# Node-match factors of the relational layers and their comparison row moved from SBUF into unused columns of a Finish PSUM bank

A Trainium2 kernel in raw Bass, reviewed for correctness before it was run.

## The reference

~~~python
import numpy as np
import jax
import jax.numpy as jnp
def _softmax(x, axis=-1):
    return jax.nn.softmax(x, axis=axis)
def _gelu(x):
    return jax.nn.gelu(x, approximate=True)
def _silu(x):
    return jax.nn.silu(x)
def _sigmoid(x):
    return jax.nn.sigmoid(x)
def _layernorm(x, axis=-1, eps=1e-05):
    m = jnp.mean(x, axis=axis, keepdims=True)
    v = jnp.var(x, axis=axis, keepdims=True)
    return (x - m) / jnp.sqrt(v + eps)
def _scatter_add(tgt, idx, src, axis=0):
    return tgt.at[idx].add(src)
def _segment_sum(src, seg, n):
    return jax.ops.segment_sum(src, seg, n)
kernel_name = 'mk_gnn_preln_d2_gnn_r32_084715'
def setup_inputs(seed: int=0):
    np.random.seed(seed)
    _w = jnp.asarray
    def _rec_inputs():
        import jax
        import jax.numpy as jnp
        _gk = jax.random.key(seed)
        x = -0.000202 + 1 * jax.random.normal(jax.random.fold_in(_gk, 1), (3125, 128), jnp.float32)
        src = jax.random.randint(jax.random.fold_in(_gk, 2), (100000,), 0, 3125, jnp.int32)
        dst = jax.random.randint(jax.random.fold_in(_gk, 3), (100000,), 0, 3125, jnp.int32)
        _o = jnp.argsort(dst, stable=True)
        src = src[_o]
        dst = dst[_o]
        edge_type_200 = jax.random.randint(jax.random.fold_in(_gk, 13), (100000,), 0, 200, jnp.int32)
        edge_weight1 = jax.random.uniform(jax.random.fold_in(_gk, 14), (100000, 1), jnp.float32, 0.0, 0.999998)
        return (x, src, dst, edge_type_200, edge_weight1)
    x, src, dst, edge_type_200, edge_weight1 = _rec_inputs()
    def _L0_gnn_setup():
        import jax, jax.numpy as jnp
        import numpy as np
        N, E, H, O, R, B = (50000, 18750, 128, 128, 200, 8)
        def _rel_layer(h, src, dst, etype, norm, V, comp, loop_w, bias, activation):
            c = comp[etype]
            num_bases, out_dim = (V.shape[0], V.shape[2])
            m = jnp.zeros((src.shape[0], out_dim), h.dtype)
            for b in range(num_bases):
                xb = h @ V[b]
                m = m + c[:, b, None] * xb[src]
            m = m * norm
            agg = jax.ops.segment_sum(m, dst, num_segments=h.shape[0])
            out = agg + bias + h @ loop_w
            return jax.nn.relu(out) if activation else out
        key = jax.random.key(seed)
        ks = jax.random.split(key, 13)
        s = 1.0 / np.sqrt(H).astype(np.float32)
        sb = 1.0 / np.sqrt(B).astype(np.float32)
        return {'feats': jax.random.normal(ks[0], (N, H), jnp.float32), 'src': jax.random.randint(ks[1], (E,), 0, N, jnp.int32), 'dst': jax.random.randint(ks[2], (E,), 0, N, jnp.int32), 'etype': jax.random.randint(ks[3], (E,), 0, R, jnp.int32), 'norm': jax.random.uniform(ks[4], (E, 1), jnp.float32), 'V1': jax.random.normal(ks[5], (B, H, H), jnp.float32) * s, 'comp1': jax.random.normal(ks[6], (R, B), jnp.float32) * sb, 'loop1': jax.random.normal(ks[7], (H, H), jnp.float32) * s, 'bias1': jnp.zeros((H,), jnp.float32), 'V2': jax.random.normal(ks[8], (B, H, O), jnp.float32) * s, 'comp2': jax.random.normal(ks[9], (R, B), jnp.float32) * sb, 'loop2': jax.random.normal(ks[10], (H, O), jnp.float32) * s, 'bias2': jnp.zeros((O,), jnp.float32)}
    _L0_gnn_all = _L0_gnn_setup()
    _L0_gnn_in = {k: v for k, v in _L0_gnn_all.items() if k in ('V1', 'comp1', 'loop1', 'bias1', 'V2', 'comp2', 'loop2', 'bias2')}
    del _L0_gnn_all
    def _L1_gnn_setup():
        import jax, jax.numpy as jnp
        import numpy as np
        N_NODES = 3125
        N_EDGES = 50000
        IN_DIM = 128
        HID_DIM = 128
        def _gcn_norm(edge_index, num_nodes):
            loops = jnp.arange(num_nodes, dtype=edge_index.dtype)
            src = jnp.concatenate([edge_index[0], loops])
            dst = jnp.concatenate([edge_index[1], loops])
            deg = jax.ops.segment_sum(jnp.ones_like(dst, dtype=jnp.float32), dst, num_segments=num_nodes)
            dinv = jnp.where(deg > 0, jax.lax.rsqrt(deg), 0.0)
            norm = dinv[src] * dinv[dst]
            return (src, dst, norm)
        def _gcn_conv(x, W, b, src, dst, norm, num_nodes):
            h = x @ W
            msg = h[src] * norm[:, None]
            out = jax.ops.segment_sum(msg, dst, num_segments=num_nodes)
            return out + b
        key = jax.random.key(seed)
        k_x, k_e, k_w1, k_w2 = jax.random.split(key, 4)
        x = jax.random.normal(k_x, (N_NODES, IN_DIM), dtype=jnp.float32)
        edge_index = jax.random.randint(k_e, (2, N_EDGES), 0, N_NODES, dtype=jnp.int64)
        s1 = 1.0 / np.sqrt(IN_DIM)
        s2 = 1.0 / np.sqrt(HID_DIM)
        W1 = jax.random.uniform(k_w1, (IN_DIM, HID_DIM), jnp.float32, -s1, s1)
        b1 = jnp.zeros((HID_DIM,), jnp.float32)
        W2 = jax.random.uniform(k_w2, (HID_DIM, HID_DIM), jnp.float32, -s2, s2)
        b2 = jnp.zeros((HID_DIM,), jnp.float32)
        return {'x': x, 'edge_index': edge_index, 'W1': W1, 'b1': b1, 'W2': W2, 'b2': b2}
    _L1_gnn_all = _L1_gnn_setup()
    _L1_gnn_in = {k: v for k, v in _L1_gnn_all.items() if k in ('W1', 'b1', 'W2', 'b2')}
    del _L1_gnn_all
    return {'x': x, 'src': src, 'dst': dst, 'edge_type_200': edge_type_200, 'edge_weight1': edge_weight1, 'L0_gnn_V1': _L0_gnn_in['V1'], 'L0_gnn_comp1': _L0_gnn_in['comp1'], 'L0_gnn_loop1': _L0_gnn_in['loop1'], 'L0_gnn_bias1': _L0_gnn_in['bias1'], 'L0_gnn_V2': _L0_gnn_in['V2'], 'L0_gnn_comp2': _L0_gnn_in['comp2'], 'L0_gnn_loop2': _L0_gnn_in['loop2'], 'L0_gnn_bias2': _L0_gnn_in['bias2'], 'L1_gnn_W1': _L1_gnn_in['W1'], 'L1_gnn_b1': _L1_gnn_in['b1'], 'L1_gnn_W2': _L1_gnn_in['W2'], 'L1_gnn_b2': _L1_gnn_in['b2']}
def reference(x, src, dst, edge_type_200, edge_weight1, L0_gnn_V1, L0_gnn_comp1, L0_gnn_loop1, L0_gnn_bias1, L0_gnn_V2, L0_gnn_comp2, L0_gnn_loop2, L0_gnn_bias2, L1_gnn_W1, L1_gnn_b1, L1_gnn_W2, L1_gnn_b2):
    import jax
    import jax.numpy as jnp
    def _L0_gnn_ref(feats, src, dst, etype, norm, V1, comp1, loop1, bias1, V2, comp2, loop2, bias2):
        import jax, jax.numpy as jnp
        import numpy as np
        N, E, H, O, R, B = (50000, 18750, 128, 128, 200, 8)
        def _rel_layer(h, src, dst, etype, norm, V, comp, loop_w, bias, activation):
            c = comp[etype]
            num_bases, out_dim = (V.shape[0], V.shape[2])
            m = jnp.zeros((src.shape[0], out_dim), h.dtype)
            for b in range(num_bases):
                xb = h @ V[b]
                m = m + c[:, b, None] * xb[src]
            m = m * norm
            agg = jax.ops.segment_sum(m, dst, num_segments=h.shape[0])
            out = agg + bias + h @ loop_w
            return jax.nn.relu(out) if activation else out
        h = _rel_layer(feats, src, dst, etype, norm, V1, comp1, loop1, bias1, True)
        h = _rel_layer(h, src, dst, etype, norm, V2, comp2, loop2, bias2, False)
        return h
    def _L1_gnn_ref(x, edge_index, W1, b1, W2, b2):
        import jax, jax.numpy as jnp
        import numpy as np
        N_NODES = 3125
        N_EDGES = 50000
        IN_DIM = 128
        HID_DIM = 128
        def _gcn_norm(edge_index, num_nodes):
            loops = jnp.arange(num_nodes, dtype=edge_index.dtype)
            src = jnp.concatenate([edge_index[0], loops])
            dst = jnp.concatenate([edge_index[1], loops])
            deg = jax.ops.segment_sum(jnp.ones_like(dst, dtype=jnp.float32), dst, num_segments=num_nodes)
            dinv = jnp.where(deg > 0, jax.lax.rsqrt(deg), 0.0)
            norm = dinv[src] * dinv[dst]
            return (src, dst, norm)
        def _gcn_conv(x, W, b, src, dst, norm, num_nodes):
            h = x @ W
            msg = h[src] * norm[:, None]
            out = jax.ops.segment_sum(msg, dst, num_segments=num_nodes)
            return out + b
        n = x.shape[0]
        src, dst, norm = _gcn_norm(edge_index, n)
        h = _gcn_conv(x, W1, b1, src, dst, norm, n)
        h = jax.nn.relu(h)
        return _gcn_conv(h, W2, b2, src, dst, norm, n)
    edge_index = jnp.stack([src, dst])
    h = jnp.maximum(_layernorm(x, axis=-1), 0.0)
    x = x + _L0_gnn_ref(h, src, dst, edge_type_200, edge_weight1, L0_gnn_V1, L0_gnn_comp1, L0_gnn_loop1, L0_gnn_bias1, L0_gnn_V2, L0_gnn_comp2, L0_gnn_loop2, L0_gnn_bias2)
    h = jnp.maximum(_layernorm(x, axis=-1), 0.0)
    x = x + _L1_gnn_ref(h, edge_index, L1_gnn_W1, L1_gnn_b1, L1_gnn_W2, L1_gnn_b2)
    return x
_drawn_inputs = setup_inputs
def setup_inputs(seed=0):
    import zlib
    import numpy as np
    out = dict(_drawn_inputs(seed))
    spreads = {'L0_gnn_bias1': (0.0, 0.1),
     'L0_gnn_bias2': (0.0, 0.483),
     'L1_gnn_b1': (0.0, 0.8),
     'L1_gnn_b2': (0.0, 0.439)}
    factors = {'L1_gnn_W1': 5.214, 'L1_gnn_W2': 3.276}
    for name, (base, spread) in spreads.items():
        noise = np.random.default_rng([zlib.crc32(name.encode()), seed]).standard_normal(out[name].shape)
        drawn = base * np.exp(spread * noise) if base else spread * noise
        out[name] = jnp.asarray(drawn.astype(out[name].dtype))
    for name, factor in factors.items():
        out[name] = (out[name] * factor).astype(out[name].dtype)
    return out
~~~

## The kernel before

This version passed the check below.

Parts that the change does not touch are left out, as marked.

~~~python
from contextlib import ExitStack
import concourse.bass as bass
import numpy as np
from concourse import mybir
ALU = mybir.AluOpType
ACT = mybir.ActivationFunctionType
AX = mybir.AxisListType
F32, F16, BF16, I32 = mybir.dt.float32, mybir.dt.float16, mybir.dt.bfloat16, mybir.dt.int32
P = 128
N, D, E, R, NB = 3125, 128, 100000, 200, 8
GROUPS = -(-N // P)
LAST_ROWS = N - (GROUPS - 1) * P
TILES = 784
GATHERED = -(-E // P)
RAW = 7
WIN = 16
WPG = P // WIN
WINDOWS = GROUPS * WPG
XG = 5
LATE = 18
EARLY_BLOCKS = LATE - 1
EARLY_PER_GROUP = 4
EARLY_SLABS = 24
SLOTS = 5
FIRST_SLOTS = 3
CARRIED_SLABS, CARRIED_BLOCKS = 2, 20
PARTS_BIAS = SLOTS - 2
FIRST_TILES = 16
LAST_WINDOWS = -(-LAST_ROWS // WIN)
SPAN = 6
CHUNK = 8
SLOTS_RING = 8
RING = SLOTS_RING * CHUNK
CHUNKS = TILES // CHUNK
WPC = 2
SRC_BLOCKS = GROUPS
AW = SRC_BLOCKS * WIN
ET = 8
ET_CHUNKS = TILES // ET
RH = R // 2
PAD_DST = 4000
EPS = 1e-5
def after(eng, sem, value):
    if isinstance(value, int) and value <= 0:
        return
    eng.wait_ge(sem, value)
def begun_early(g):
    return not isinstance(g, int) or g < EARLY_SLABS
def is_group(g, number):
    return isinstance(g, int) and g == number
class Chain:
    def __init__(self, eng, sem, base=0):
        self.eng, self.sem, self.at, self.count = eng, sem, base, 0
    def link(self, ins):
        self.at, self.count = self.at + 1, self.count + 1
        ins.then_inc(self.sem, 1)
        self.eng.wait_ge(self.sem, self.at)
def semaphore(nc, t, ctx, name):
    if t.second_branch and t.numbers:
        return ctx.enter_context(nc.semaphore(name, num=t.numbers.pop()))
    made = ctx.enter_context(nc.semaphore(name))
    if t.first_branch:
        t.numbers.append(made.num)
    return made
def flat(ap):
    return ap.rearrange("p a b -> p (a b)")
def one(ap, g):
    if isinstance(g, int):
        return ap[:, g, :]
    return ap[:, bass.ds(g, 1), :].rearrange("p a b -> p (a b)")
def prepare(nc, io, t):
    x, src, dst, norm = io["x"], io["src"], io["dst"], io["edge_weight1"]
    with ExitStack() as ctx:
        sb = lambda n, s, d: ctx.enter_context(nc.sbuf_tensor("pre_" + n, s, d))
        sem = lambda n: ctx.enter_context(nc.semaphore("pre_" + n))
# ... lines 76 to 82 left out
        win_lo, ring_lo = sb("win_lo", [P, WINDOWS], F32), sb("ring_lo", [P, WINDOWS], F32)
        kk = sb("kk", [P, SPAN], F32)
        before, begun = sb("before", [P, RAW, WINDOWS], BF16), sb("begun", [P, RAW, WINDOWS], BF16)
        first, count = sb("first", [P, WINDOWS], F32), sb("count", [P, WINDOWS], F32)
        r1, r2, wrong = sb("r1", [P, WINDOWS], F32), sb("r2", [P, WINDOWS], F32), sb("wrong", [P, WINDOWS], F32)
        bad, pos_f = sb("bad", [P, 1], F32), sb("pos_f", [P, WINDOWS, SPAN], F32)
        ones_bf = sb("ones_bf", [P, P], BF16)
        ia, fa = sb("ia", [P, TILES], I32), sb("fa", [P, TILES], F32)
        comp = sb("comp", [RH, 2, 2 * NB], F32)
        rest = sb("rest", [RH, 2, 2 * NB], F32)
        ps = lambda n: ctx.enter_context(nc.psum_tensor("pre_" + n, [P, 512], F32))
# ... lines 94 to 113 left out
        def _(sp):
# ... lines 115 to 118 left out
            sp.dma_start(t.X[0:LAST_ROWS, GROUPS - 1, :], x[(GROUPS - 1) * P:N, :]).then_inc(x_in[-1], 16)
            edge_loads(sp, raw_dst, dst, dst_in)
            h_rows = t.h1_dram.rearrange("(g p) d -> p g d", p=P)
            for c in range(GROUPS // XG):
# ... lines 123 to 134 left out
            for i, name in enumerate(("L1_gnn_b1", "L1_gnn_b2")):
                sp.dma_start(t.bias_all[i][:, :], io[name].rearrange("(a n) -> a n", a=1).to_broadcast([P, D])).then_inc(w_in, 16)
            sp.wait_ge(w_in, 10 * 16)
            sp.wait_ge(h_out, GROUPS // XG * 16)
        @block.scalar
        def _(act):
# ... lines 141 to 148 left out
            for c in range(GROUPS // XG):
                act.wait_ge(var_ready, c + 1)
                cols = rstd[:, c * XG:(c + 1) * XG]
                nc.scalar.activation(cols, cols, ACT.Sqrt).then_inc(sd_ready, 1)
                if c:
                    relu(c - 1)
            relu(GROUPS // XG - 1)
            for out, pair, done in ((t.dst, ps_dst, dst_t), (t.norm, ps_norm, norm_t)):
                act.wait_ge(done, 1)
                nc.scalar.activation(out[:, 0:4 * P], pair[0][:, :], ACT.Copy).then_inc(columns_kept, 1)
                nc.scalar.activation(out[:, 4 * P:TILES], pair[1][:, 0:TILES - 4 * P], ACT.Copy).then_inc(columns_kept, 1)
        @block.gpsimd
        def _(pool):
# ... lines 162 to 173 left out
            io_ = lambda out, pattern, base=0, cm=0: g.iota(out, pattern=pattern, base=base, channel_multiplier=cm,
                                                           allow_small_or_imprecise_dtypes=True).then_inc(consts_set, 1)
            io_(win_lo[:, :], [[WIN, WINDOWS]])
            io_(tile_lo[:, :], [[0, P]], cm=1)
            io_(tile_hi[:, :, :], [[P, RAW], [0, P]])
            io_(ring_lo[:, :], [[CHUNK, WINDOWS // WPC], [0, WPC]], base=-CHUNK)
            io_(kk[:, :], [[1, SPAN]])
            io_(t.neg_win[:, :], [[-WIN, WINDOWS]])
            io_(t.win512[:, :], [[512, WINDOWS]])
            io_(t.iota16[:, :], [[1, WIN]])
            io_(t.keys400[:, :], [[1, SRC_BLOCKS], [32, WIN]])
            io_(t.iota128[:, :], [[1, P]])
            io_(t.type_id[:, :], [[RH, 2]], cm=1)
# ... lines 187 to 218 left out
        def _(dve):
            v = nc.vector
            k = Chain(dve, ve)
            def finish_scale(c):
                cols = slice(c * XG, (c + 1) * XG)
                dve.wait_ge(sd_ready, c + 1)
                k.link(v.reciprocal(rstd[:, cols], rstd[:, cols]))
                v.scalar_tensor_tensor(out=shift[:, cols], in0=mv[:, cols, 0], scalar=-1.0, in1=rstd[:, cols],
                                       op0=ALU.mult, op1=ALU.mult).then_inc(scale_ready, 1)
            for c in range(GROUPS // XG):
# ... lines 229 to 247 left out
            wide = [P, RAW, WINDOWS]
            v.tensor_tensor(before[:, :, :], t_max[:, :].unsqueeze(2).to_broadcast(wide),
                            win_lo[:, :].unsqueeze(1).to_broadcast(wide), ALU.is_lt).then_inc(before_ready, 1)
            v.scalar_tensor_tensor(out=begun[:, :, :], in0=win_lo[:, :].unsqueeze(1).to_broadcast(wide), scalar=float(WIN),
                                   in1=t_min[:, :].unsqueeze(2).to_broadcast(wide), op0=ALU.add, op1=ALU.is_gt).then_inc(begun_ready, 1)
            dve.wait_ge(idx_table_ready, 1)
            k.link(v.tensor_single_scalar(ia[:, :], t.idx[:, :], 7, ALU.logical_shift_right))
            k.link(v.tensor_copy(fa[:, :], ia[:, :]))
            dve.wait_ge(columns_kept, 2)
            v.scalar_tensor_tensor(out=t.key[:, :], in0=t.dst[:, :], scalar=32.0, in1=fa[:, :], op0=ALU.mult, op1=ALU.add)
            k.link(v.tensor_single_scalar(ia[:, :], t.idx[:, :], P - 1, ALU.bitwise_and))
            k.link(v.tensor_copy(t.src_lo[:, :], ia[:, :]))
            dve.wait_ge(before_done, 1)
            k.link(v.tensor_scalar(first[:, :], ps_before[:, 0:WINDOWS], float(TILES - SPAN), None, ALU.min))
            k.link(v.tensor_tensor(pos_f[0:1, :, :], first[0:1, :].unsqueeze(2).to_broadcast([1, WINDOWS, SPAN]),
                                   kk[0:1, :].unsqueeze(1).to_broadcast([1, WINDOWS, SPAN]), ALU.add))
            k.link(v.tensor_copy(t.pos[:, :, :], pos_f[0:1, :, :]))
            k.link(v.tensor_single_scalar(t.pos[:, :, :], t.pos[:, :, :], RING - 1, ALU.bitwise_and))
# ... lines 266 to 273 left out
            k.link(v.tensor_tensor(wrong[:, :], wrong[:, :], r1[:, :], ALU.add))
            k.link(v.scalar_tensor_tensor(out=r1[:, :], in0=first[:, :], scalar=float(SPAN), in1=count[:, :],
                                          op0=ALU.add, op1=ALU.is_lt))
            k.link(v.tensor_tensor(wrong[:, :], wrong[:, :], r1[:, :], ALU.add))
            used = slice(0, (GROUPS - 1) * WPG + LAST_WINDOWS)
            k.link(v.tensor_tensor(r1[:, used], first[:, used], ring_lo[:, used], ALU.is_lt))
            k.link(v.scalar_tensor_tensor(out=r2[:, used], in0=first[:, used], scalar=float(SPAN - 3 * CHUNK), in1=ring_lo[:, used],
                                          op0=ALU.add, op1=ALU.is_gt))
            k.link(v.tensor_tensor(r1[:, used], r1[:, used], r2[:, used], ALU.add))
# ... lines 283 to 291 left out
class Coefficients:
    def __init__(self, nc, io, t, ctx, name):
        self.nc, self.io, self.t = nc, io, t
        sem = lambda n: semaphore(nc, t, ctx, f"{name}_{n}")
        self.etype = ctx.enter_context(nc.sbuf_tensor(f"{name}_types", [RH, 4, ET * P], I32))
        self.onehot = ctx.enter_context(nc.sbuf_tensor(f"{name}_onehot", [RH, 2, 2, ET * P], BF16))
        self.ps = ctx.enter_context(nc.psum_tensor(f"{name}_ps", [P, 512], F32))
        self.etype_in = [sem(f"types_in{s}") for s in range(4)]
        self.onehot_ready, self.product_done, self.coef_ready = sem("onehot_ready"), sem("product_done"), sem("coef_ready")
    def load(self, eng, m, s):
        after(eng, self.onehot_ready, m - 3)
        count = ET * P if not isinstance(m, int) else min(ET * P, E - m * ET * P)
        rows = self.io["edge_type_200"].rearrange("(a n) -> a n", a=1)
        eng.dma_start(self.etype[:, s, 0:count], rows[:, bass.ds(m * ET * P, count)].to_broadcast([RH, count]))\
           .then_inc(self.etype_in[s], 16)
    def make_onehot(self, eng, m, quarter_m, s):
# ... lines 308 to 323 left out
    def scale(self, eng, m):
        eng.wait_ge(self.product_done, m + 1)
        for l in range(2):
            ins = self.nc.vector.tensor_tensor(self.t.coef[l][:, bass.ds(m * ET, ET), :],
                                               self.ps[:, 0:ET * 2 * NB].rearrange("p (e l b) -> p l e b", l=2, b=NB)[:, l, :, :],
                                               self.t.norm[:, bass.ds(m * ET, ET)].unsqueeze(2).to_broadcast([P, ET, NB]), ALU.mult)
        ins.then_inc(self.coef_ready, 1)
class Finish:
    def __init__(self, nc, t, ctx, name, layer):
        self.nc, self.t, self.layer = nc, t, layer
        sb = lambda n, s, d: ctx.enter_context(nc.sbuf_tensor(f"{name}_{n}", s, d))
        sem = lambda n: semaphore(nc, t, ctx, f"{name}_{n}")
# ... lines 336 to 338 left out
        self.ps_h = ctx.enter_context(nc.psum_tensor(f"{name}_ps_h", [P, 512], F32))
        self.ps_o = ctx.enter_context(nc.psum_tensor(f"{name}_ps_o", [P, 512], F32))
# ... lines 341 to 355 left out
    def act_stage(self, act, g):
# ... lines 357 to 359 left out
        self.hold(act, self.turned, g + 1)
        self.nc.scalar.activation(self.hT[:, :], self.ps_h[:, 0:P], ACT.Copy).then_inc(self.hT_ready, 1)
    def pe_turn(self, pe, g):
        after(pe, self.hT_ready, g)
        pe.wait_ge(self.staged, g + 1)
        self.nc.tensor.transpose(self.ps_h[:, 0:P], self.h_stage[:, :], self.t.ident[:, :]).then_inc(self.turned, 1)
    def pe_out(self, pe, g):
        t, m = self.t, self.nc.tensor
# ... lines 368 to 374 left out
    def pe_turn_new(self, pe, g):
        pe.wait_ge(self.hn_ready, g + 1)
        self.nc.tensor.transpose(self.ps_h[:, P:2 * P], self.hn[:, :], self.t.ident[:, :]).then_inc(self.hn_turned, 1)
    def pe_w1(self, pe, g):
        pe.wait_ge(self.hnT_ready, g + 1)
# ... lines 380 to 390 left out
    def act_hnT(self, act, g):
        self.hold(act, self.w1_done, g)
        self.hold(act, self.hn_turned, g + 1)
        self.nc.scalar.activation(self.hnT[:, :], self.ps_h[:, P:2 * P], ACT.Copy).then_inc(self.hnT_ready, 1)
    def act_parts(self, act, g, rows_dram=None):
        t, s = self.t, self.nc.scalar
# ... lines 397 to 402 left out
            act.dma_start(rows_dram[bass.ds(g * P, P), :], one(t.HP[0], g)).then_inc(self.rows_out, 16)
    def dve_x(self, dve, g):
        t, v = self.t, self.nc.vector
        self.k = Chain(dve, self.chain, 8 * g)
        after(dve, self.xs_kept, g)
        dve.wait_ge(self.out_done, g + 1)
        v.tensor_tensor(self.xs[:, :], self.ps_o[:, 0:P], one(t.X, g), ALU.add).then_inc(self.xs_ready, 1)
        dve.wait_ge(self.xs_ready, g + 1)
        self.k.link(v.bn_stats(self.stats[:, :], self.xs[:, :]))
        dve.sem_inc(self.sem_passed, 1)
        self.k.link(v.bn_aggr(self.mv[:, :], self.stats[:, :]))
        v.tensor_scalar(self.roots[:, 0:1], self.mv[:, 1:2], EPS, None, ALU.add)
        v.tensor_scalar(self.roots[:, 1:2], t.deg[:, bass.ds(g, 1)], 1.0, None, ALU.add).then_inc(self.var_ready, 1)
    def dve_norm(self, dve, g):
        t, v, k = self.t, self.nc.vector, self.k
        dve.wait_ge(self.sd_ready, g + 1)
        k.link(v.reciprocal(self.roots[:, :], self.roots[:, :]))
        v.tensor_scalar(t.dinv[:, bass.ds(g, 1)], self.roots[:, 1:2], 1.0, None, ALU.mult)
        k.link(v.tensor_scalar(self.r[:, :], self.xs[:, :], self.mv[:, 0:1], self.roots[:, 0:1], ALU.subtract, ALU.mult))
        v.tensor_scalar(self.hn[:, :], self.r[:, :], 0.0, None, ALU.max).then_inc(self.hn_ready, 1)
    def dve_parts(self, dve, g):
        t, v, k = self.t, self.nc.vector, self.k
        after(dve, self.parts_kept, 2 * g)
        dve.wait_ge(self.w1_done, g + 1)
        k.link(v.tensor_scalar(self.hp[:, :], self.ps_o[:, P:2 * P], self.roots[:, 1:2], None, ALU.mult))
        split(v, k, self.hp, self.r, self.parts, self.parts_ready)
        assert k.count == 8
def split(v, k, whole, r, parts, done):
    k.link(v.tensor_scalar(parts[:, 0, :], whole[:, :], 1.0, None, ALU.mult))
    k.link(v.tensor_tensor(r[:, :], whole[:, :], parts[:, 0, :], ALU.subtract))
    k.link(v.tensor_scalar(parts[:, 1, :], r[:, :], 1.0, None, ALU.mult))
    v.tensor_tensor(parts[:, 2, :], r[:, :], parts[:, 1, :], ALU.subtract).then_inc(done, 1)
def relational_layer(nc, io, t, layer, rows_in, rows_out):
    name = f"rel{layer}"
    with ExitStack() as ctx:
        sb = lambda n, s, d: ctx.enter_context(nc.sbuf_tensor(f"{name}_{n}", s, d))
        sem = lambda n: semaphore(nc, t, ctx, f"{name}_{n}")
        ps = lambda n: ctx.enter_context(nc.psum_tensor(f"{name}_{n}", [P, 512], F32))
        idx = [sb(f"idx{i}", [P, n * CHUNK], I32) for i, n in enumerate((2, 2, 4))]
        match = [sb(f"match{i}", [P, SPAN, WIN], F32) for i in range(2)]
        C = [sb(f"C{i}", [P, SPAN, NB, WIN], F32) for i in range(2)]
        Z = [sb(f"Z{i}", [P, P], F32) for i in range(2)]
        fin = Finish(nc, t, ctx, name, layer)
        ps_z = [ps("ps_z0"), ps("ps_z1")]
        ps_t = ps("ps_t")
        idx_ready = sem("idx_ready")
        ring_even, ring_odd = t.first_in if layer == 0 else (sem("ring_even"), sem("ring_odd"))
        z_done, t_done = sem("z_done"), sem("t_done")
        match_ready, c_ready, z_ready, zt_ready = sem("match_ready"), sem("c_ready"), sem("z_ready"), sem("zt_ready")
        passed = sem("waits_passed")
        ring = t.ring
        M = [sb(f"M{i}", [P, SPAN, AW], BF16) for i in range(2)]
        lo = [sb(f"lo{i}", [P, SPAN, P], BF16) for i in range(2)]
        A = sb("A", [P, SRC_BLOCKS, P], F16)
        ps_a = [ps("ps_a0"), ps("ps_a1")]
        m_ready, a_done, a_kept = sem("m_ready"), sem("a_done"), sem("a_kept")
        deg_done, deg_kept, a_out = sem("deg_done"), sem("deg_kept"), sem("a_out")
        co = Coefficients(nc, io, t, ctx, name) if layer == 0 else None
        if layer == 1:
            early_sum, ps_early = sb("early_sum", [P, P], F32), ps("ps_early")
            early_in = [sem(f"early_in{s}") for s in range(FIRST_SLOTS)]
            early_done, early_kept = sem("early_done"), sem("early_kept")
            early_summed = sem("early_summed")
        block = ctx.enter_context(nc.Block())
        AHEAD = 6
        def hold(eng, s, value):
            if isinstance(value, int) and value <= 0:
                return
            eng.wait_ge(s, value)
            eng.sem_inc(passed, 1)
        def groups(eng, body):
            for g in range(4):
                body(g // 2, g % 2)
            end = LATE if layer else 20
            with eng.Fori(2, end // 2) as pair:
                for parity in range(2):
                    body(pair, parity)
            for g in range(end, GROUPS):
                body(g // 2, g % 2)
        def early_slab(g, i):
            if layer == 1 and is_group(g, GROUPS - 1):
                return EARLY_SLABS - 2 if i == 6 else None
            if layer == 0 or not isinstance(g, int) or g < LATE or i not in range(0, 2 * EARLY_PER_GROUP, 2):
# ... lines 486 to 556 left out
                    stage(0, SLOTS_RING)
                for i in range(c * CHUNK, (c + 1) * CHUNK):
                    g_.indirect_dma_start(ring[:, i, :], None, rows_in, bass.IndirectOffsetOnAxis(ap=t.idx[:, i:i + 1], axis=0))\
                      .then_inc(landed, 16)
            with pool.Fori(1, CHUNKS // SLOTS_RING) as m:
                for s in range(SLOTS_RING):
                    chunk(m, s)
            for s in range(CHUNKS % SLOTS_RING):
                chunk(CHUNKS // SLOTS_RING, s, is_end=True)
        if layer == 0:
            @block.sync
            def _(sp):
                for m in range(AHEAD):
                    co.load(sp, m, m % 4)
                def group(pair, parity):
                    first, count = chunks_next(pair, parity)
                    for i in range(count):
                        co.load(sp, first + i, (first + i) % 4 if isinstance(first, int) else i)
                groups(sp, group)
        else:
            @block.sync
            def _(sp):
                for n in range(EARLY_SLABS):
                    if n % 2:
                        sp.wait_ge(a_out, (n if n < 4 else n // 2 + 2) * 16 + 16)
                    after(sp, early_done, n - (FIRST_SLOTS - 1))
                    sp.dma_start(flat(t.slots[n % FIRST_SLOTS][:, 0:EARLY_BLOCKS, :]), t.A_dram[n, :, 0:EARLY_BLOCKS * P]).then_inc(early_in[n % FIRST_SLOTS], 16)
                sp.wait_ge(early_done, EARLY_SLABS)
                for s in range(FIRST_SLOTS):
                    sp.dma_start(flat(t.slots[s][:, EARLY_BLOCKS:, :]), t.A_dram[s, :, EARLY_BLOCKS * P:]).then_inc(t.a_in[s], 16)
        @block.vector
        def _(dve):
            v = nc.vector
            if layer == 0:
                for m in range(AHEAD):
                    co.make_onehot(dve, m, m // 4, m % 4)
                    if m:
                        co.scale(dve, m - 1)
                co.scale(dve, AHEAD - 1)
            regs = [dve.alloc_register(f"{name}_first{i}") for i in range(WPG)]
            slab_regs = [dve.alloc_register(f"{name}_slab_first{i}") for i in range(WPG)]
            def build_factors(j, bj, i, start):
                s = i % 2
                after(dve, a_done, bj - 1)
                for k in range(SPAN):
                    tile = bass.ds(start + k, 1)
                    v.tensor_scalar(M[s][:, k, :], t.keys400[:, :], t.win512[:, bass.ds(j, 1)], t.key[:, tile],
                                    ALU.add, ALU.is_equal)
                    ins = v.tensor_scalar(lo[s][:, k, :], t.iota128[:, :], t.src_lo[:, tile], None, ALU.is_equal)
                ins.then_inc(m_ready, 1)
            def match_nodes(j, i, start):
                s = i % 2
                tiles = bass.ds(start, SPAN)
                shape = [P, SPAN, WIN]
                v.scalar_tensor_tensor(out=match[s][:, :, :], in0=t.dst[:, tiles].unsqueeze(2).to_broadcast(shape),
                                       scalar=t.neg_win[:, bass.ds(j, 1)],
                                       in1=t.iota16[:, :].unsqueeze(1).to_broadcast(shape),
                                       op0=ALU.add, op1=ALU.is_equal).then_inc(match_ready, 1)
            def weigh(j, i, start):
                s, tiles = i % 2, bass.ds(start, SPAN)
                after(dve, z_done, j - 1)
                dve.wait_ge(match_ready, j + 1)
                shape = [P, SPAN, NB, WIN]
                v.tensor_tensor(C[s][:, :, :, :], match[s][:, :, :].unsqueeze(2).to_broadcast(shape),
                                t.coef[layer][:, tiles, :].unsqueeze(3).to_broadcast(shape), ALU.mult).then_inc(c_ready, 1)
            def keep_early(g, n):
                dve.wait_ge(early_done, n + 1)
                v.tensor_reduce(early_sum[:, :], ps_early[:, 0:3 * P].rearrange("p (c n) -> p n c", c=3), AX.X, ALU.add)\
                 .then_inc(early_summed, 1)
                dve.wait_ge(fin.parts_kept, 2 * (g - 1))
                dve.wait_ge(early_summed, 2 * n + 1)
                v.tensor_tensor(early_sum[:, :], early_sum[:, :], t.HP[0][:, n, :], ALU.add).then_inc(early_summed, 1)
                dve.wait_ge(early_summed, 2 * n + 2)
                v.scalar_tensor_tensor(out=t.HP[1][:, n, :], in0=early_sum[:, :], scalar=t.dinv[:, n:n + 1],
                                       in1=t.bias_all[0][:, :], op0=ALU.mult, op1=ALU.add).then_inc(early_kept, 1)
            def keep_deg(g, order):
                dve.wait_ge(deg_done, order + 1)
                v.tensor_scalar(t.deg[:, bass.ds(g, 1)], fin.ps_h[:, 2 * P:2 * P + 1], 1.0, None, ALU.mult).then_inc(deg_kept, 1)
            def finish(g, pair, parity, i):
                built = slab(pair, parity)
                if i == layer and completes(built):
                    keep_deg(built[0], built[1])
                if layer == 0:
                    return
                if i == 1:
                    fin.dve_x(dve, g)
                elif i == 3:
                    fin.dve_norm(dve, g)
                elif i == 7:
                    fin.dve_parts(dve, g)
            def group(pair, parity):
                g = pair * 2 + parity
                dve.load(regs, t.first[0:1, bass.ds(g * WPG, WPG)])
                starts = [dve.snap(r, min_val=0, max_val=TILES - SPAN) for r in regs]
                built = slab(pair, parity)
                if built:
                    dve.load(slab_regs[0:built[3]], t.first[0:1, bass.ds(built[0] * WPG + built[2], built[3])])
                    slab_starts = [dve.snap(r, min_val=0, max_val=TILES - SPAN) for r in slab_regs[0:built[3]]]
                made, chunks = chunks_next(pair, parity)
                if layer == 0:
                    dve.wait_ge(co.coef_ready, min(made, ET_CHUNKS) if isinstance(made, int) else made)
                for i in range(WPG):
                    n = chunk_made(chunks, i)
# ... lines 660 to 686 left out
        def _(pe):
            m_ = nc.tensor
            if layer == 0:
                for m in range(AHEAD):
                    co.multiply(pe, m, m % 2)
            regs = [pe.alloc_register(f"{name}_pos{i}") for i in range(SPAN)]
            def early(n):
                pe.wait_ge(fin.parts_kept, 2 * EARLY_BLOCKS)
# ... lines 695 to 705 left out
            def group(pair, parity):
# ... lines 707 to 710 left out
                for i in range(WPG):
                    if i < windows(g):
                        j, s = g * WPG + i, i % 2
                        pe.load(regs, t.pos[0:1, bass.ds(j, 1), 0:SPAN].rearrange("p a b -> p (a b)"))
                        at = [pe.snap(r, min_val=0, max_val=RING - 1) for r in regs]
                        if i % WPC == 0:
# ... lines 717 to 725 left out
                        pe.wait_ge(c_ready, j + 1)
                        for k in range(SPAN):
                            ins = m_.matmul(ps_z[s][:, 0:P], C[s][:, k, :, :].rearrange("p b w -> p (b w)"), one(ring, at[k]),
                                            start=(k == 0), stop=(k == SPAN - 1))
                        ins.then_inc(z_done, 1)
                    w = window_built(built, i)
                    if w is not None:
                        bj, s = built[1] * WPG + w, w % 2
                        after(pe, a_kept, bj - 1)
                        pe.wait_ge(m_ready, bj + 1)
                        for k in range(SPAN):
                            ins = m_.matmul(ps_a[s][:, 0:AW], lo[s][:, k, :], M[s][:, k, :], start=(k == 0), stop=(k == SPAN - 1))
                        ins.then_inc(a_done, 1)
                    made, chunks = chunks_next(pair, parity)
# ... lines 740 to 756 left out
                if completes(built):
                    pe.wait_ge(a_kept, (built[1] + 1) * WPG)
                    for b in range(SRC_BLOCKS):
                        ins = m_.matmul(fin.ps_h[:, 2 * P:2 * P + 1], A[:, b, :], t.ones16[:, 0:1],
                                        start=(b == 0), stop=(b == SRC_BLOCKS - 1))
                    ins.then_inc(deg_done, 1)
# ... lines 763 to 768 left out
        def _(act):
            s_ = nc.scalar
            def keep_zt(g, i):
                j = g * WPG + i
                hold(act, t_done, j + 1)
                if i == 0:
                    hold(act, fin.out_done, g)
                s_.activation(fin.ZT[:, :, i * WIN:(i + 1) * WIN],
                              ps_t[:, 0:P].rearrange("p (b w) -> p b w", b=NB), ACT.Copy).then_inc(zt_ready, 1)
            def finish(g, i):
# ... lines 779 to 786 left out
            def group(pair, parity):
# ... lines 788 to 790 left out
                for i in range(WPG):
# ... lines 792 to 797 left out
                    if w is not None:
# ... lines 799 to 801 left out
                        hold(act, a_done, built[1] * WPG + (w + 1))
                        s_.activation(A[:, :, w * WIN:(w + 1) * WIN],
                                      ps_a[w % 2][:, 0:AW].rearrange("p (b w) -> p b w", w=WIN), ACT.Copy).then_inc(a_kept, 1)
                    if 0 < i <= windows(g):
                        keep_zt(g, i - 1)
# ... lines 807 to 820 left out
def dense_layer(nc, t, layer, out):
    name = f"gcn{layer}"
    last = layer == 1
    with ExitStack() as ctx:
        sb = lambda n, s, d: ctx.enter_context(nc.sbuf_tensor(f"{name}_{n}", s, d))
        sem = lambda n: semaphore(nc, t, ctx, f"{name}_{n}")
        ps = lambda n: ctx.enter_context(nc.psum_tensor(f"{name}_{n}", [P, 512], F32))
        A = t.slots
# ... lines 829 to 939 left out
class DenseTail:
    def __init__(self, nc, t, ctx, name, last):
        self.nc, self.t, self.last = nc, t, last
        sem = lambda n: semaphore(nc, t, ctx, f"{name}_{n}")
        self.z_ready, self.passed = sem("z_ready"), sem("waits_passed")
        self.layer = 1 if last else 0
        if not last:
            sb = lambda n, s, d: ctx.enter_context(nc.sbuf_tensor(f"{name}_{n}", s, d))
            ps = lambda n: ctx.enter_context(nc.psum_tensor(f"{name}_{n}", [P, 512], F32))
# ... lines 949 to 1041 left out
class AnyOrder:
    def __init__(self, nc, t, ctx, name, rows_in):
        self.nc, self.t, self.rows_in, self.name = nc, t, rows_in, name
        sb = lambda n, s, d: ctx.enter_context(nc.sbuf_tensor(f"{name}_{n}", s, d))
        sem = lambda n: semaphore(nc, t, ctx, f"{name}_{n}")
        self.idx, self.rows = sb("idx", [P, 1], I32), sb("rows", [P, D], F32)
        self.match = sb("match", [P, P], F32)
        self.idx_ready, self.landed, self.done, self.passed = sem("idx_ready"), sem("landed"), sem("done"), sem("pool_waits_passed")
        self.match_ready, self.factor_ready, self.sum_ready = sem("match_ready"), sem("factor_ready"), sem("sum_ready")
# ... lines 1051 to 1068 left out
    def one_hot(self, dve, g, tile, n):
        dve.wait_ge(self.done, n + 1)
        self.nc.vector.tensor_scalar(self.match[:, :], self.t.iota128[:, :], self.t.group_lo[:, bass.ds(g, 1)],
                                     self.t.dst[:, bass.ds(tile, 1)], ALU.add, ALU.is_equal).then_inc(self.match_ready, 1)
        dve.wait_ge(self.match_ready, n + 1)
def any_order_relational(nc, t, layer, rows_in, rows_out):
    name = f"any_rel{layer}"
    with ExitStack() as ctx:
        ps = lambda n: ctx.enter_context(nc.psum_tensor(f"{name}_{n}", [P, 512], F32))
        C = ctx.enter_context(nc.sbuf_tensor(f"{name}_C", [P, NB, P], F32))
# ... lines 1079 to 1083 left out
        HB = NB // 2
# ... lines 1085 to 1088 left out
        def _(pe):
            m_ = nc.tensor
            pe.sem_inc(way.done, 1)
            with pe.Fori(0, GROUPS) as g:
                pe.wait_ge(fin.staged, g + 1)
                m_.transpose(fin.ps_h[:, 0:P], fin.h_stage[:, :], t.ident[:, :]).then_inc(fin.turned, 1)
                with pe.Fori(0, TILES) as tile:
                    n = g * TILES + tile
                    way.wait_rows(pe, tile, n)
                    pe.wait_ge(way.factor_ready, n + 1)
                    if layer == 0:
                        m_.matmul(ps_d[:, 0:1], way.match[:, :], t.ones[:, 0:1], start=True, stop=True)
                    for h in range(2):
                        ins = m_.matmul(ps_z[h][:, :], way.rows[:, :], C[:, h * HB:(h + 1) * HB, :].rearrange("p b n -> p (b n)"),
# ... lines 1103 to 1110 left out
        def _(act):
            with act.Fori(0, GROUPS) as g:
                nc.scalar.activation(fin.h_stage[:, :], one(t.H, g), ACT.Copy).then_inc(fin.staged, 1)
                fin.hold(act, fin.turned, g + 1)
                nc.scalar.activation(fin.hT[:, :], fin.ps_h[:, 0:P], ACT.Copy).then_inc(fin.hT_ready, 1)
                if layer == 0:
                    fin.act_relu(act, g, rows_out)
# ... lines 1118 to 1123 left out
        def _(dve):
# ... lines 1125 to 1128 left out
            with dve.Fori(0, GROUPS) as g:
# ... lines 1130 to 1132 left out
                with dve.Fori(0, TILES) as tile:
                    n = g * TILES + tile
                    way.one_hot(dve, g, tile, n)
                    shape = [P, NB, P]
                    v.tensor_tensor(C[:, :, :], way.match[:, :].unsqueeze(1).to_broadcast(shape),
                                    t.coef[layer][:, bass.ds(tile, 1), :].rearrange("p a b -> p (a b)").unsqueeze(2).to_broadcast(shape),
                                    ALU.mult).then_inc(way.factor_ready, 1)
                    dve.wait_ge(way.done, n + 2)
# ... lines 1141 to 1153 left out
def any_order_gcn(nc, t, layer, rows_in, rows_out, out):
    name = f"any_gcn{layer}"
    last = layer == 1
    with ExitStack() as ctx:
        z = ctx.enter_context(nc.sbuf_tensor(f"{name}_z", [P, P], F32))
        ps_g = ctx.enter_context(nc.psum_tensor(f"{name}_ps_g", [P, 512], F32))
        tail = DenseTail(nc, t, ctx, name, last)
        way = AnyOrder(nc, t, ctx, name, rows_in)
        chain, stored = semaphore(nc, t, ctx, f"{name}_chain"), semaphore(nc, t, ctx, f"{name}_stored")
# ... lines 1163 to 1171 left out
        def _(pe):
            pe.sem_inc(way.done, 1)
            def group(g):
                with pe.Fori(0, TILES) as tile:
                    n = tile + g * TILES
                    way.wait_rows(pe, tile, n)
                    pe.wait_ge(way.match_ready, n + 1)
                    nc.tensor.matmul(ps_g[:, 0:P], way.match[:, :], way.rows[:, :], start=True, stop=True).then_inc(way.done, 1)
                if not last:
                    pe.wait_ge(tail.z_ready, g + 1)
# ... lines 1182 to 1223 left out
def program(nc, io, out, force_slow=False):
    t = Tensors()
    t.numbers, t.first_branch, t.second_branch = [], False, False
    with ExitStack() as ctx:
        sb = lambda n, s, d: ctx.enter_context(nc.sbuf_tensor(n, s, d))
        dram = lambda n, s, d: nc.dram_tensor(n, s, d, kind="Internal").ap()
# ... lines 1230 to 1237 left out
        t.idx = sb("idx_table", [P, TILES], I32)
        t.dst, t.norm = sb("dst_table", [P, TILES], F32), sb("norm_table", [P, TILES], F32)
        t.src_lo, t.key = sb("src_lo_table", [P, TILES], F32), sb("key_table", [P, TILES], F32)
        t.comp = sb("comp_parts", [RH, 3, 2, 2 * NB], BF16)
        t.neg_win, t.win512 = sb("neg_win", [P, WINDOWS], F32), sb("win512", [P, WINDOWS], F32)
        t.group_lo = sb("group_lo", [P, GROUPS], F32)
        t.iota16, t.keys400, t.iota128 = sb("iota16", [P, WIN], F32), sb("keys400", [P, AW], F16), sb("iota128", [P, P], F16)
        t.type_id = sb("type_id", [P, 2], F32)
        t.pos, t.first, t.slow = sb("pos", [1, WINDOWS, SPAN], I32), sb("first", [1, WINDOWS], I32), sb("slow", [1, 1], I32)
        t.deg, t.dinv = sb("deg", [P, GROUPS], F32), sb("dinv", [P, GROUPS], F32)
        t.ring = sb("ring", [P, RING, D], F32)
        t.first_in = [ctx.enter_context(nc.semaphore(n)) for n in ("ring_even", "ring_odd")]
# ... lines 1250 to 1252 left out
        right = lambda c, n, s, d: c.enter_context(nc.sbuf_tensor(n, s, d, side="right"))
        left = lambda c, n, s, d: c.enter_context(nc.sbuf_tensor(n, s, d))
        t.HP, t.S = [None, None], [None, None]
        t.first_branch = True
        with nc.If(slow == 0):
            with ExitStack() as parts:
                t.a_in = [semaphore(nc, t, parts, f"slab_in{s}") for s in range(SLOTS)]
# ... lines 1260 to 1270 left out
                t.ps_g = [parts.enter_context(nc.psum_tensor(f"ps_g{s}", [P, 512], F32)) for s in range(SLOTS)]
# ... lines 1272 to 1284 left out
_INS = ["x", "src", "dst", "edge_type_200", "edge_weight1", "L0_gnn_V1", "L0_gnn_comp1", "L0_gnn_loop1", "L0_gnn_bias1",
        "L0_gnn_V2", "L0_gnn_comp2", "L0_gnn_loop2", "L0_gnn_bias2", "L1_gnn_W1", "L1_gnn_b1", "L1_gnn_W2", "L1_gnn_b2"]
def kernel(**inputs):
# ... lines 1288 to 1293 left out
    for name in _INS:
        a = _np.ascontiguousarray(inputs[name])
        arrays[f"in_{name}_dram"] = a
        io[name] = nc.dram_tensor(f"in_{name}_dram", a.shape, _mybir.dt.from_np(a.dtype), kind="ExternalInput").ap()
    out = nc.dram_tensor("out_0_dram", (N, D), _mybir.dt.float32, kind="ExternalOutput").ap()
# ... lines 1299 to 1302 left out
~~~

## The change

The relational layers build a node-match mask per window on VectorE and multiply it by the edge coefficients to form `C`. This version keeps both match buffers, and a copy of the 16-entry node row, in the unused columns of `fin.ps_h` from `MATCH_COL` on. `match_nodes` and `weigh` then each take one tensor input from PSUM and one from SBUF. That leaves the SBUF read interface shared with GpSimd free for the gathers, and it needs no new PSUM bank.

~~~diff
--- before.py
+++ after.py
@@ -27,8 +27,9 @@
 PARTS_BIAS = SLOTS - 2
 FIRST_TILES = 16
 LAST_WINDOWS = -(-LAST_ROWS // WIN)
 SPAN = 6
+MATCH_COL = 272
 CHUNK = 8
 SLOTS_RING = 8
 RING = SLOTS_RING * CHUNK
 CHUNKS = TILES // CHUNK
@@ -438,12 +439,15 @@
         sb = lambda n, s, d: ctx.enter_context(nc.sbuf_tensor(f"{name}_{n}", s, d))
         sem = lambda n: semaphore(nc, t, ctx, f"{name}_{n}")
         ps = lambda n: ctx.enter_context(nc.psum_tensor(f"{name}_{n}", [P, 512], F32))
         idx = [sb(f"idx{i}", [P, n * CHUNK], I32) for i, n in enumerate((2, 2, 4))]
-        match = [sb(f"match{i}", [P, SPAN, WIN], F32) for i in range(2)]
         C = [sb(f"C{i}", [P, SPAN, NB, WIN], F32) for i in range(2)]
         Z = [sb(f"Z{i}", [P, P], F32) for i in range(2)]
         fin = Finish(nc, t, ctx, name, layer)
+        match_cols = [fin.ps_h[:, MATCH_COL + i * SPAN * WIN:MATCH_COL + (i + 1) * SPAN * WIN] for i in range(2)]
+        match = [cols.rearrange("p (k w) -> p k w", w=WIN) for cols in match_cols]
+        nodes = fin.ps_h[:, MATCH_COL + 2 * SPAN * WIN:MATCH_COL + 2 * SPAN * WIN + WIN]
+        nodes_ready = sem("nodes_ready")
         ps_z = [ps("ps_z0"), ps("ps_z1")]
         ps_t = ps("ps_t")
         idx_ready = sem("idx_ready")
         ring_even, ring_odd = t.first_in if layer == 0 else (sem("ring_even"), sem("ring_odd"))
@@ -592,8 +596,10 @@
                     co.make_onehot(dve, m, m // 4, m % 4)
                     if m:
                         co.scale(dve, m - 1)
                 co.scale(dve, AHEAD - 1)
+            v.tensor_copy(nodes, t.iota16[:, :]).then_inc(nodes_ready, 1)
+            dve.wait_ge(nodes_ready, 1)
             regs = [dve.alloc_register(f"{name}_first{i}") for i in range(WPG)]
             slab_regs = [dve.alloc_register(f"{name}_slab_first{i}") for i in range(WPG)]
             def build_factors(j, bj, i, start):
                 s = i % 2
@@ -607,18 +613,18 @@
             def match_nodes(j, i, start):
                 s = i % 2
                 tiles = bass.ds(start, SPAN)
                 shape = [P, SPAN, WIN]
-                v.scalar_tensor_tensor(out=match[s][:, :, :], in0=t.dst[:, tiles].unsqueeze(2).to_broadcast(shape),
+                v.scalar_tensor_tensor(out=match[s], in0=t.dst[:, tiles].unsqueeze(2).to_broadcast(shape),
                                        scalar=t.neg_win[:, bass.ds(j, 1)],
-                                       in1=t.iota16[:, :].unsqueeze(1).to_broadcast(shape),
+                                       in1=nodes.unsqueeze(1).to_broadcast(shape),
                                        op0=ALU.add, op1=ALU.is_equal).then_inc(match_ready, 1)
             def weigh(j, i, start):
                 s, tiles = i % 2, bass.ds(start, SPAN)
                 after(dve, z_done, j - 1)
                 dve.wait_ge(match_ready, j + 1)
                 shape = [P, SPAN, NB, WIN]
-                v.tensor_tensor(C[s][:, :, :, :], match[s][:, :, :].unsqueeze(2).to_broadcast(shape),
+                v.tensor_tensor(C[s][:, :, :, :], match[s].unsqueeze(2).to_broadcast(shape),
                                 t.coef[layer][:, tiles, :].unsqueeze(3).to_broadcast(shape), ALU.mult).then_inc(c_ready, 1)
             def keep_early(g, n):
                 dve.wait_ge(early_done, n + 1)
                 v.tensor_reduce(early_sum[:, :], ps_early[:, 0:3 * P].rearrange("p (c n) -> p n c", c=3), AX.X, ALU.add)\
~~~

## The check

The check is the build for the chip, then a run in the instruction-level simulator with its race detector on. The run must end, and the outputs must be finite and agree with the reference within bounds. The ways it can end:

A. it passes
B. a data race: two accesses to the same memory (SBUF, PSUM or DRAM) that nothing orders, a PSUM bank conflict among them
C. a semaphore race: a wait that different increments can meet, or an increment or clear that is not ordered with a wait and can change what the wait sees
D. deadlock or hang: instructions wait on each other for ever, whether the build finds the cycle, the simulator stops, or the run times out
E. NaN or inf turns up in an output or on the way
F. wrong values: finite, but they differ from the reference by more than the check allows
G. a read of memory that was never written or still holds another tile's data, or an access out of bounds
H. the build refuses the kernel: no space, an operand or instruction that the hardware rules do not allow, or a check of the builder such as low-precision accumulation
I. the chip stops the program with an error

## The review, before the run

**Space and columns.** `SPAN * WIN` is 96. The match buffers take columns 272–367 and 368–463, and `nodes` takes 464–479. All of this lies inside the 512 fp32 of one bank. The visible users of `ps_h` are `0:P`, `P:2*P` and `2*P:2*P + 1`, so no bytes overlap. A layer already holds eight banks: `ps_h`, `ps_o`, two `ps_z`, `ps_t`, two `ps_a`, and `co.ps` or `ps_early`. The match data therefore had to share a bank.

**Operand rules.** `match_nodes` reads `t.dst` from SBUF and `nodes` from PSUM. `weigh` reads `match[s]` from PSUM and `t.coef` from SBUF. Each has one PSUM tensor input, which is the limit. All PSUM writes are fp32. The shapes `[P, 6, 16]` and `[P, 6, 8, 16]` are as before.

**Uninitialised reads.** `nodes` is written whole, and `dve.wait_ge(nodes_ready, 1)` precedes its first reader. Each match buffer is written whole before `weigh` waits on `match_ready, j + 1`. These are safe.

**Written-bits.** A transpose or a `start=True` matmul into `ps_h` clears bits across the bank but leaves data in other columns alone. VectorE writes do not touch the bits. The deg accumulation is one uninterrupted run on PE. Values should survive.

**Semaphores.** `nodes_ready` has one increment and one wait per layer. It is made by the same helper as its neighbours. `match_ready` and `c_ready` counts are unchanged. The extra number per layer is a small budget risk.

**Reuse of match.** `match[s]` for window j replaces window j−2, whose reader is an earlier instruction of the same VectorE stream. This is as before.

**Sharing the bank with PE and ACT.** This place deserves the least trust. `ps_h` was touched by VectorE only in `keep_deg`, once per built slab and behind `deg_done`. VectorE now touches it twice per window, over 24·8 + 4 = 196 windows per layer, plus the `nodes` copy.

PE writes the same bank in `pe_turn` (`self.nc.tensor.transpose(self.ps_h[:, 0:P], ...)`), in `pe_turn_new` and in the deg matmuls. ScalarE reads it in `act_stage` and `act_hnT`. All of these span 128 partitions, so every quadrant is shared. The Trainium skill's PSUM page says that two engines may not access one bank and quadrant at once, even at disjoint columns, and that the hardware does not arbitrate.

Among the waits that could separate them are these:
- `pe_turn` waits on `hT_ready` and `staged`, both signalled by ScalarE. Neither says anything about a running `match_nodes` or `weigh`.
- `act_stage` holds on `turned`, a PE signal.
- `match_nodes` has no wait of its own. `weigh` waits on `z_done, j - 1` and `match_ready`, and neither covers a transpose into `ps_h`.
- `pe.wait_ge(c_ready, j + 1)` orders PE after `weigh(j)` only. VectorE may then be in the match or weigh of window j+1 while PE transposes or ScalarE copies out.
- PE and ScalarE never wait on `nodes_ready`, so the first copy into the bank is unordered with the first group's transpose too.

So PE write against VectorE read or write, and ScalarE read against VectorE write, are unordered on one bank. The change adds no wait to close this. Elsewhere the kernel respects banks: `ps_z0`/`ps_z1` are separate banks for 128 columns each, and `ps_t` is single-buffered although its bank has spare columns. A detector that works by bank reports this in the first relational layer. Only one that compares exact bytes would let it pass, and then the values would be right.

**Numerics.** The same integers are compared in fp32 and the 0/1 mask is unchanged. This is safe.

Chances: A 0.18, B 0.73, C 0.02, D 0.01, E 0.01, F 0.02, G 0.01, H 0.02, I 0.00.

Forecast: B

## The result

The version failed with a data race.

~~~text
PsumBankConflict: PSUM bank conflict (core 0): DVE WRITE(rel0_ps_h) and the earlier PE WRITE(rel0_ps_h) both use PSUM bank 0, partitions 0-31, and nothing orders them: the earlier instruction is PE instruction #352 and engine DVE is only synchronized with PE instructions through #351. Two engines may not access one 2048-byte PSUM bank within the same 32-partition quadrant at the same time, reads included and whether or not their bytes overlap (here partitions 0-127 on PE and 0-127 on DVE): the bank is one single-ported RAM per partition and the hardware does not arbitrate. On trn2 the NEFF runs to completion and NRT reports TRAINIUM_NC_ERROR_TYPE_PSUM_COLLISION (NRT_EXEC_COMPLETED_WITH_ERR, code 1004), a colliding read can return corrupted data and a colliding Activation or DVE write is mostly dropped; measured for every pairing of a PE write, an Activation read or write and a DVE read or write in one block, clean across quadrants and across banks. Order the two with a semaphore wait, or put them on different banks. (neuron-cc's scheduler fences such pairs, in a pass concourse does not run; Tile serializes the accesses to each PSUM bank.)
Prior Instruction I-5459 :  PE Matmult wait:S[rel0_staged]>=1 out=[dt.float32@rel0_ps_h_set:[[512, 128], [1, 128]]] in=[dt.float32@ident_set:[[128, 128], [1, 128]], dt.float32@rel0_h_stage_set:[[128, 128], [1, 128]]] start_tensor_calc=True stop_tensor_calc=True is_transpose=True tile_size=(128, 128) tile_position=(0, 0)  update:S[rel0_turned]++1
Current Instruction I-1224 : DVE TensorCopy out=[dt.float32@rel0_ps_h_set+464:[[512, 128], [1, 16]]] in=[dt.float32@iota16_set:[[16, 128], [1, 16]]]  update:S[rel0_nodes_ready]++1
~~~

## Why

**The fault.** The change puts `nodes` and both `match` buffers in unused columns of `fin.ps_h`. PE and ScalarE already work in that bank, and the change adds no wait that separates VectorE from them. Its only new wait is VectorE waiting for itself: `v.tensor_copy(nodes, t.iota16[:, :]).then_inc(nodes_ready, 1)` followed by `dve.wait_ge(nodes_ready, 1)`.

**The pair reported.** The PE side is the transpose in `pe_turn`, `self.nc.tensor.transpose(self.ps_h[:, 0:P], ...)`. The message gives its wait as `S[rel0_staged]>=1`, which is `pe.wait_ge(self.staged, g + 1)` at g = 0. For g = 0, `after(pe, self.hT_ready, g)` returns without waiting.

The VectorE side is the copy into `nodes`. Its output `rel0_ps_h_set+464` is column 272 + 2·96 = 464, for 16 columns. The transpose writes columns 0–127. The bytes are disjoint, but both use PSUM bank 0 on partitions 0–127.

**Why nothing orders them.** In code order, VectorE runs the six coefficient steps, the last of them `co.scale(dve, AHEAD - 1)`, and then the copy. The last PE signal it has waited for is `self.product_done, m + 1` with m = 5. PE runs its six `co.multiply` calls and goes on to the groups.

The message says VectorE is synchronised with PE through #351, and the transpose is #352. This fits #351 being the end of the sixth multiply, though the body of `multiply` is left out. No VectorE wait in the printed code is on `turned`, and the change gives PE no wait for `nodes_ready`. Either instruction may come first. In this run the transpose did.

**More behind it.** The detector names only this pair. By the code, the same gap can recur in each group. `match_nodes` writes `ps_h` with no wait of its own, while PE transposes into `ps_h[:, 0:P]` and ScalarE copies it out with `self.ps_h[:, 0:P], ACT.Copy`. In layer 1, `pe_turn_new` and `act_hnT` use `P:2 * P`. The run does not show which of these pairs are unordered, and parts of the group bodies are left out.

**Repair.** No repair is shown. A wait for `nodes_ready` on PE before the first transpose would order the reported pair (not run). It would leave the per-window traffic as it is.

A private bank is not available. Layer 0 holds `ps_h`, `ps_o`, two `ps_z`, `ps_t`, two `ps_a` and `co.ps`, which is eight. Layer 1 has `ps_early` in place of `co.ps`.

The smallest repair the evidence supports has three parts:
- restore `match = [sb(f"match{i}", [P, SPAN, WIN], F32) for i in range(2)]` with its indexing;
- restore `in1=t.iota16[:, :].unsqueeze(1).to_broadcast(shape)`;
- drop `nodes`, `nodes_ready` and `MATCH_COL`.

This cures the fault, because VectorE's mask work leaves the bank altogether. As an edit of this version it is not run, but its text is the kernel before, which passed. Keeping the masks in `ps_h` would need VectorE's uses of the bank ordered in both directions against those of PE and ScalarE (not run).

**Not involved.** The shapes, the fp32 dtype, the one-PSUM-input rule and the `match_ready` and `c_ready` counts have no part in the report.

**Not settled.** It is not shown whether the values would have been right without the bank rule, or how many further conflicts stand behind the first.

## On a chip

Yes, it would do harm wherever the accesses overlap in time: the Trainium skill's PSUM page and the tool message both say that a colliding VectorE write is mostly dropped, a colliding read can return wrong data, and the run ends with status 1004. By the code, a dropped copy can leave `nodes` wrong, and every mask of that layer compares against it. Nothing shown says how often the two would meet in the same cycle on a device.

## The review in hindsight

The forecast and the cause were right. The step that decided it was to set the new VectorE accesses against the other engines of the same bank instead of the same bytes. The review then took the waits that it listed in turn and found that none linked them. It named the very pair that was reported: "the first copy into the bank is unordered with the first group's transpose too". It also counted eight banks, which explains why no private one could be had.

One argument is too broad. The review says of the waits in `weigh` that "neither covers a transpose". `after(dve, z_done, j - 1)` waits for PE matmuls, and PE matmuls complete in program order. So it does cover every transpose that PE issued before the matmul of window j−2. It does not cover a later one. The tool counts in the same way, "synchronized with PE instructions through #351".

For that reason the startup copy was the stronger evidence. It comes before any `z_done` wait, and its last PE wait is visible in `co.scale`. The review placed it last, as an addition.

## What to carry to other kernels

When a buffer moves into spare columns of a PSUM bank, list every engine that touches that bank in the same 32-partition quadrants, whatever the columns, and find a wait for each pair in both directions. Start with one-time setup writes at the head of an engine's block: find the last signal that engine waited for, then see what the other engines may do after it. A semaphore that only its own engine waits for orders nothing across engines by itself. A wait on a signal attached to a PE matmul or transpose covers the matmuls and transposes that PE issued up to that instruction, because these complete in program order; by itself it covers nothing later.
